# Two-layer graph attention followed by a quantised feed-forward block

A Trainium2 kernel in raw Bass, and a series of changes to it. Each change is traced through the code, then its result is given.

`one_neighbour` runs one instruction stream per engine inside an `nc.Block`: on PE, Scalar and Vector a prologue, `body(0)`, a `Fori` over the middle groups and a final `body(G - 1)`, with four row tiles of 128 per group and 16 tiles in all. Vector finds the largest entry of each row of `X`, Pool looks those indices up once more in `idx_dram` and gathers context rows by the result, and PE, Scalar and Vector compute two attention layers whose result Pool adds into `X`. The feed-forward weights arrive as FP32 pieces in six `raw` slots, are rounded into the two halves of `w16` by Scalar or Pool, and are clipped by Vector into `wq`; activations are quantised per row and pass through the double-buffered `xqT`, `hid` and `hqT`. Counting semaphores order the engines, a `Chain` orders dependent Vector instructions, and PSUM tensors such as `ps_1`, `ps_2` and `ps_g` are reused under those counts.

## The kernel

This version passes the check below. Parts that the changes do not touch are left out, as marked.

~~~python
import concourse.bass as bass
from concourse import mybir
from contextlib import ExitStack
FP32 = mybir.dt.float32
FP16 = mybir.dt.float16
BF16 = mybir.dt.bfloat16
ALU = mybir.AluOpType
ACT = mybir.ActivationFunctionType
AX = mybir.AxisListType
P = 128
G, N, F_IN = 4, 512, 128
H, F_OUT = 8, 64
D = H * F_OUT
FF = 2048
RT = N // P
NT = G * RT
KD = D // P
KF = FF // P
FC = FF // D
HK = KF // 2
LRELU_ALPHA = 0.2
MASK_VAL = -10000000000.0
EPS = 1e-5
QMAX = 127.0
QMIN_SCALE = 1e-5
ROUND16 = 1536.0
class Chain:
    def __init__(self, eng, sem, base=0):
        self.eng, self.sem, self.base, self.n = eng, sem, base, 0
    def __call__(self, ins):
        self.add(ins)
        self.eng.wait_ge(self.sem, self.base + self.n)
    def add(self, ins):
        self.n += 1
        ins.then_inc(self.sem, 1)
def general_attention(nc, A, x2, ident, sb, pb, sem):
    x_v = A["x"].rearrange("g (t p) d -> g p t d", p=P)
# ... lines 38 to 41 left out
    W = [sb("gp_gat_w0", [P, 1, D], FP32), sb("gp_gat_w1", [P, KD, D], FP32)]
# ... lines 43 to 64 left out
    t_dram = nc.dram_tensor("t_scratch", [H, N], FP32)
# ... lines 66 to 78 left out
    KC = [1, KD]
    TPL = H * RT
    with nc.Block() as block:
        @block.sync
        def _(sp):
# ... lines 84 to 89 left out
            with sp.Fori(0, G) as g:
                sp.wait_ge(x2_ready, 1 + g)
                sp.dma_start(xg[:], x_v[bass.ds(g, 1)].rearrange("o p t d -> (o p) t d")).then_inc(x_in, 16)
                sp.dma_start(ctxT[:, 0, :], A["ctxT"][bass.ds(g, 1)].rearrange("o f n -> (o f) n")).then_inc(x_in, 16)
                for l in range(2):
                    sp.wait_ge(st_ready, 2 * g + l + 1)
# ... lines 96 to 106 left out
        def _(pe):
# ... lines 108 to 110 left out
            with pe.Fori(0, G) as g:
                pe.wait_ge(x_in, 32 * g + 32)
                for l in range(2):
                    XT = ctxT if l == 0 else hT
# ... lines 115 to 142 left out
                    with pe.Fori(0, H) as h:
                        pe.wait_ge(feat_ready, 12 * g + (RT if l == 0 else 3 * RT))
                        for t in range(RT):
                            k = t % 2
# ... lines 147 to 167 left out
        def _(act):
            act.sem_inc(p_ready, 1)
            act.sem_inc(pT_ready, 1)
            with act.Fori(0, G) as g:
                for l in range(2):
# ... lines 173 to 177 left out
                    for t in range(RT):
                        act.wait_ge(feat_mm, base + (0 if l == 0 else 2 * RT) + t + 1)
                        nc.scalar.copy(feat[:, t, :], psA[t % 2][:]).then_inc(feat_ready, 1)
                    with act.Fori(0, H) as h:
# ... lines 182 to 199 left out
        def _(dve):
# ... lines 201 to 215 left out
            with dve.Fori(0, G) as g:
                link = Chain(dve, chain, before + g * per_all)
                dve.wait_ge(x_in, 32 * g + 32)
                for t in range(RT):
                    link.add(nc.vector.bn_stats(st[:, t, :], xg[:, t, :]))
# ... lines 221 to 233 left out
                for l in range(2):
# ... lines 235 to 263 left out
                    dve.wait_ge(o_ready, 1 + (2 * g + l + 1) * TPL)
                    nc.vector.tensor_scalar(feat[:], o[:], 0.0, None, ALU.min).then_inc(m_ready, 1)
                    dve.wait_ge(elu_e, 2 * g + l + 1)
                    link(nc.vector.scalar_tensor_tensor(
# ... lines 268 to 274 left out
def feed_forward(nc, A, x2, wq, wdeq, ident16, sb, pb, sem):
# ... lines 276 to 306 left out
    with nc.Block() as block:
# ... lines 308 to 324 left out
            def transpose_x(g2, i2, n, first=False):
                pe.wait_ge(xq, g2 + 1)
                if not first:
                    pe.wait_ge(xqT_ready, n)
                for c in range(KD):
                    last = nc.tensor.transpose(ps_x[:, c * P:(c + 1) * P], q16_t(g2, i2)[:, c * P:(c + 1) * P], ident16[:])
                last.then_inc(xT, 1)
# ... lines 332 to 336 left out
            def hidden(n, j, first=False):
                pe.wait_ge(xqT_ready, n + 1)
                for c in range(FC):
                    if not (first and c < 2):
                        pe.wait_ge(silu, FC * n + c - 1)
                    for kc in range(KD):
                        last = nc.tensor.matmul(ps_1[c % 2][:], xqT[:, j, kc, :], w1q[:, kc, c * D:(c + 1) * D],
                                                start=(kc == 0), stop=(kc == KD - 1))
                    last.then_inc(f1, 1)
# ... lines 346 to 388 left out
        def _(act):
            def copy_xT(n, j, first=False):
                act.wait_ge(xT, n + 1)
                if not first:
                    act.wait_ge(f1, FC * (n - 1))
                nc.scalar.activation(xqT[:, j].rearrange("p c n -> p (c n)"), ps_x[:], ACT.Copy,
                                     bias=-ROUND16).then_inc(xqT_ready, 1)
            def silus(n, i, g, j, first=False):
                if i == 0:
                    act.wait_ge(xdq_ready, g + 1)
                if not first:
                    act.wait_ge(hq, n - 1)
                for c in range(FC):
                    act.wait_ge(f1, FC * n + c + 1)
                    nc.scalar.activation(hid[:, j, c * D:(c + 1) * D], ps_1[c % 2][:], ACT.Silu,
                                         scale=xdq[:, i:i + 1]).then_inc(silu, 1)
            def copy_hT(n, j):
                act.wait_ge(hT, 2 * n + 1)
                if not (isinstance(n, int) and n < 2):
                    act.wait_ge(f2, n - 1)
                nc.scalar.activation(hqT[:, j, 0:HK].rearrange("p c n -> p (c n)"), ps_h[0][:], ACT.Copy,
                                     bias=-ROUND16).then_inc(hqT_a, 1)
# ... lines 411 to 431 left out
        def _(dve):
            def dequant_x():
                nc.vector.tensor_scalar(xdq[:], xan[:], wdeq[:, 0:1], None, ALU.mult).then_inc(xdq_ready, 1)
            PER_X, PER_T = RT * 4 + 1 + 4, 4
            def prepare_x(g, link):
# ... lines 437 to 452 left out
                dve.wait_ge(chain, link.base + link.n)
                nc.vector.tensor_scalar(xve[:], xmv[:, :, 1], EPS, None, ALU.add).then_inc(xvar, 1)
                dve.wait_ge(xrstd, g + 1)
                link(nc.vector.tensor_tensor(xan[:], xam[:], xrs[:], ALU.mult))
# ... lines 457 to 465 left out
                last.then_inc(xq, 1)
            def round_h(n, j, link, first=False):
                dve.wait_ge(silu, FC * (n + 1))
                link(nc.vector.tensor_reduce(ham[:, j, 0:1], hid[:, j, :], AX.X, ALU.max, apply_absolute_value=True))
                link(nc.vector.tensor_scalar(ham[:, j, 1:2], ham[:, j, 0:1], QMIN_SCALE, 1.0 / QMAX, ALU.max, ALU.mult))
                link(nc.vector.reciprocal(ham[:, j, 2:3], ham[:, j, 1:2]))
                link(nc.vector.tensor_scalar(ham[:, j, 3:4], ham[:, j, 1:2], wdeq[:, 1:2], None, ALU.mult))
                if not first:
                    dve.wait_ge(hT, 2 * (n - 1))
                nc.vector.tensor_scalar(h16[:, j, :], hid[:, j, :], ham[:, j, 2:3], ROUND16,
                                        ALU.mult, ALU.add).then_inc(hq, 1)
            def copy_hT(n, j, first=False):
                dve.wait_ge(hT, 2 * n + 2)
                if not first:
                    dve.wait_ge(f2, n - 1)
                nc.vector.tensor_scalar(hqT[:, j, HK:KF].rearrange("p c n -> p (c n)"), ps_h[1][:], -ROUND16, None,
                                        ALU.add).then_inc(hqT_b, 1)
# ... lines 483 to 520 left out
            result(NT - 1, (NT - 1) % 2)
def wait(eng, sem, value):
    if not isinstance(value, int) or value > 0:
        eng.wait_ge(sem, value)
def at(tensor, i):
    if isinstance(i, int):
        return tensor[:, i]
    return tensor[:, bass.ds(i, 1)].rearrange("p o d -> p (o d)")
def one_neighbour(nc, A, wq, wdeq, ident, ident16, verdict, sb, pb, sem):
    NS = 6
    PC = FF
    X = sb("x_all", [P, NT, D], FP32)
    raw = sb("w_raw", [P, NS, PC], FP32)
    slot = [[0, 1, 2, 3], [4, 5, 0, 1]]
    w16 = sb("w_rounded", [P, 2, PC], FP16)
    wsums = sb("w_sums", [P, 2, KD], FP32)
# ... lines 537 to 551 left out
    E = sb("elu_exp", [P, 2, D], FP32)
# ... lines 553 to 579 left out
    HA = 4 * H
# ... lines 581 to 583 left out
    NSQ = 11 + HA
# ... lines 585 to 599 left out
    idx_dram = nc.dram_tensor("idx_scratch", [NT * P, 1], mybir.dt.uint32)
# ... lines 601 to 604 left out
    ff_v = [A["ff1"].rearrange("(c p) f -> p c f", p=P), A["ff2"].rearrange("(c p) d -> p c d", p=P)]
    names = ("id_set ones_set sel_set half_set chain summed wtotal scaled rounded pool_rounded wq_done idx_ready "
             "b1_ready yT_mm yT_cp h0_mm e0 h0_done g1_mm e1 g1_done sq_done x2_done xvar xrstd xq xdq_ready "
             "xT xqT_ready f1 silu hq hTt hqT_a hqT_b f2 outr asq_done norm_sq norm_ready n_mm pow_in pow_out "
             "c_ready warmed c_mm v_in v_mm verdict_ready pow2_in pow2_out").split()
    S = {n: sem("s_" + n) for n in names}
    (id_set, ones_set, sel_set, half_set, chain, summed, wtotal, scaled, rounded, pool_rounded, wq_done, idx_ready,
     b1_ready, yT_mm, yT_cp, h0_mm, e0, h0_done, g1_mm, e1, g1_done, sq_done, x2_done, xvar, xrstd, xq, xdq_ready,
     xT, xqT_ready, f1, silu, hq, hTt, hqT_a, hqT_b, f2, outr, asq_done, norm_sq, norm_ready, n_mm, pow_in, pow_out,
     c_ready, warmed, c_mm, v_in, v_mm, verdict_ready, pow2_in, pow2_out) = (S[n] for n in names)
    x_in = [sem(f"s_x_in{g}") for g in range(G)]
    ff_in = [[sem(f"s_ff_in{i}_{c}") for c in range(KD)] for i in range(2)]
    w0_in, w1_in, b_in, ctx_in, row_in = (sem(f"s_{n}") for n in ("w0_in", "w1_in", "b_in", "ctx_in", "row_in"))
    idx_out, cg_in = [sem("s_idx_out0"), sem("s_idx_out")], sem("s_cg_in")
    idx2_in = [sem(f"s_idx2_in{t}") for t in range(RT)]
    stored = [sem(f"s_stored{i}") for i in range(2)]
    def store_places(eng, g):
        eng.dma_start(idx_v[:, g, :], idx[:, g * RT:(g + 1) * RT, :].rearrange("p t o -> p (t o)")).then_inc(idx_out[min(g, 1)], 16)
    def first_banks(g):
        if isinstance(g, int) and g == 0:
            return ps_1[0], [ps_g[1], ps_1[1], ps_g[0], ps_1[0]]
        return ps_g[0], [ps_g[1], ps_g[0], ps_g[1], ps_g[0]]
    with nc.Block() as block:
        @block.sync
        def _(sp):
            def load_x(g):
                sp.dma_start(X[:, g * RT:(g + 1) * RT, :].rearrange("p t d -> p (t d)"), x_v[:, g, :]).then_inc(x_in[g], 16)
            def load_piece(i, c):
                dst, src = raw[:, slot[i][c], :], ff_v[i]
                n = KD if i == 0 else KF
                src = src[:, c * n // KD:(c + 1) * n // KD, :].rearrange("p c f -> p (c f)") if i == 0 else \
                    src[:, c * n // KD:(c + 1) * n // KD, :]
                if i:
                    dst = dst.rearrange("p (c f) -> p c f", f=D)
                sp.dma_start(dst, src).then_inc(ff_in[i][c], 16)
            load_x(0)
            sp.dma_start(w0[:], A["w0"]).then_inc(w0_in, 16)
            sp.dma_start(b0T[:], A["b0T"]).then_inc(b_in, 16)
            sp.dma_start(b1[:], A["b"][1].partition_broadcast(96)).then_inc(b_in, 16)
            load_piece(0, 0)
            sp.wait_ge(x_in[0], 16)
            load_piece(0, 1)
            sp.wait_ge(idx_out[0], 16)
            load_x(1)
            sp.wait_ge(idx2_in[RT - 1], 16)
            load_piece(0, 2)
            sp.wait_ge(cg_in, 16 * RT)
            load_piece(0, 3)
            sp.dma_start(w1[:], A["w1"].rearrange("(c p) d -> p c d", p=P)).then_inc(w1_in, 16)
            sp.wait_ge(ff_in[0][3], 16)
            load_x(2)
            sp.wait_ge(w1_in, 16)
            load_piece(1, 0)
            sp.wait_ge(x_in[2], 16)
            load_piece(1, 1)
            for c in range(2, KD):
                sp.wait_ge(rounded, c - 1)
                sp.wait_ge(ff_in[1][c - 2], 16)
                load_piece(1, c)
            sp.wait_ge(ff_in[1][2], 16)
            load_x(3)
            sp.wait_ge(rounded, 3)
            sp.dma_start(raw[:, 2, :].rearrange("p (t f) -> p t f", f=F_IN),
                         A["ctx"].rearrange("g (t p) f -> p (g t) f", p=P)).then_inc(ctx_in, 16)
            sp.wait_ge(rounded, KD + 1)
            sp.dma_start(a_rows, A["a_rows"]).then_inc(row_in, 16)
            with sp.Fori(0, G) as g:
# ... lines 672 to 678 left out
        def _(pool):
# ... lines 680 to 687 left out
            pool.wait_ge(half_set, 1)
            def second_places(g):
                if g:
                    pool.wait_ge(idx_ready, RT * (g + 1))
                    store_places(pool, g)
                    pool.wait_ge(idx_out[1], 16 * g)
                else:
                    pool.wait_ge(idx_out[0], 16)
                for t in range(RT):
                    n = RT * g + t
                    nc.gpsimd.indirect_dma_start(
                        out=idx2[:, n, :], out_offset=None, in_=idx_dram.ap(),
                        in_offset=bass.IndirectOffsetOnAxis(ap=idx[:, n, :], axis=0)).then_inc(idx2_in[t], 16)
            def gather(g):
                wait(pool, yT_mm, g)
                for t in range(RT):
                    pool.wait_ge(idx2_in[t], 16 * (g + 1))
                    nc.gpsimd.indirect_dma_start(
                        out=cg[:, t, :], out_offset=None, in_=ctx_rows,
                        in_offset=bass.IndirectOffsetOnAxis(ap=idx2[:, RT * g + t, :], axis=0)).then_inc(cg_in, 16)
            def add_x(n, j):
                pool.wait_ge(g1_done, n + 1)
                x = at(X, n)
                nc.gpsimd.tensor_tensor(x, x, gb[:, j, :], ALU.add).then_inc(x2_done, 1)
            def root(m):
                pool.wait_ge(xvar, m + 1)
                nc.gpsimd.tensor_tensor(xrs[:], xve[:], nhalf[:], ALU.pow).then_inc(xrstd, 1)
            second_places(0)
            gather(0)
            second_places(1)
            gather(1)
            for g in range(G):
                for t in range(RT):
                    if t == 2:
                        root(2 * g)
                    add_x(RT * g + t, t % 2)
                if g == 0:
                    pool.wait_ge(scaled, 2)
                    for c in (1, 3):
                        if c == 3:
                            root(1)
                        pool.wait_ge(wq_done, KD + c - 1)
                        nc.gpsimd.tensor_scalar(w16[:, 1, :], raw[:, slot[1][c], :], wscale[:, 1:2], ROUND16,
                                                ALU.mult, ALU.add).then_inc(pool_rounded, 1)
                if g == 1:
                    second_places(2)
                    gather(2)
                if g:
                    root(2 * g + 1)
                if g == 1:
                    second_places(3)
                    gather(3)
            pool.wait_ge(sq_done, NT)
            nc.gpsimd.tensor_scalar(rms[:], sumsq[:], 1.0 / N, EPS, ALU.mult, ALU.add).then_inc(pow2_in, 1)
            pool.wait_ge(pow2_in, 1)
# ... lines 743 to 746 left out
        def _(pe):
            def weight_total(i):
                pe.wait_ge(summed, 2 * i + 2)
                nc.tensor.matmul(ps_2[:, i:i + 1], ones[:], wsum[:, i:i + 1], start=True, stop=True).then_inc(wtotal, 1)
            def gat_transpose(g):
                wait(pe, g1_done, RT * g)
                pe.wait_ge(cg_in, 16 * RT * (g + 1))
                for t in range(RT):
                    last = nc.tensor.transpose(first_banks(g)[0][:, t * P:(t + 1) * P], cg[:, t, :], ident[:])
                last.then_inc(yT_mm, 1)
            def gat_first(g, pieces=range(KD)):
                for c in pieces:
                    if c == 0:
                        pe.wait_ge(yT_cp, g + 1)
                    if c >= 2 and not (isinstance(g, int) and g == 0):
                        pe.wait_ge(h0_done, KD * g + c - 1)
                    nc.tensor.matmul(first_banks(g)[1][c][:], w0[:, c * P:(c + 1) * P], yT[:],
                                     start=True, stop=True).then_inc(h0_mm, 1)
            def gat_second(g, tiles):
                for t in tiles:
                    if t == 0:
                        pe.wait_ge(h0_done, KD * (g + 1))
                    if t >= 2:
                        pe.wait_ge(g1_done, RT * g + t - 1)
                    ps = ps_g[(t + 1) % 2]
                    nc.tensor.matmul(ps[:], sel[:], b1p[:], start=True, stop=False)
                    for c in range(KD):
                        last = nc.tensor.matmul(ps[:], hT[:, c, t * P:(t + 1) * P], w1[:, c, :],
                                                start=False, stop=(c == KD - 1))
                    last.then_inc(g1_mm, 1)
            def transpose_x(n, i):
                if i % 2 == 0:
                    pe.wait_ge(xq, n // 2 + 1 if isinstance(n, int) else (n - i) // 2 + i // 2 + 1)
                wait(pe, xqT_ready, n)
                for c in range(KD):
                    last = nc.tensor.transpose(ps_x[:, c * P:(c + 1) * P],
                                               q16[:, i // 2, i % 2, c * P:(c + 1) * P], ident16[:])
                last.then_inc(xT, 1)
            w1q = wq[0][:].rearrange("p (c f) -> p c f", c=KD)
            w2q = wq[1][:].rearrange("p (c d) -> p c d", c=KF)
            def hidden(n, j):
                pe.wait_ge(xqT_ready, n + 1)
                if isinstance(n, int) and n == 0:
                    pe.wait_ge(h0_done, KD)
                for c in range(FC):
                    wait(pe, silu, FC * n + c - 1)
                    for kc in range(KD):
                        last = nc.tensor.matmul(ps_1[c % 2][:], xqT[:, j, kc, :], w1q[:, kc, c * D:(c + 1) * D],
                                                start=(kc == 0), stop=(kc == KD - 1))
                    last.then_inc(f1, 1)
# ... lines 797 to 803 left out
                                                   ident16[:])
                    last.then_inc(hTt, 1)
            def project(n, j, part):
                if part == 0:
                    wait(pe, outr, n)
                pe.wait_ge((hqT_a, hqT_b)[part], n + 1)
                if isinstance(n, int) and n == 0 and part == 0:
                    pe.wait_ge(wq_done, 2 * KD)
                for kc in range(part * HK, (part + 1) * HK):
                    last = nc.tensor.matmul(ps_2[:], hqT[:, j, kc, :], w2q[:, kc, :],
                                            start=(kc == 0), stop=(kc == KF - 1))
                if part == 1:
                    last.then_inc(f2, 1)
            def body(g, gat=True, final=False):
                for i in range(RT):
                    n = RT * g + i
                    transpose_h(n, i % 2)
                    if not (final and i == RT - 1):
                        hidden(n + 1, (i + 1) % 2)
                    if gat and i == 0:
                        gat_transpose(g + 1)
                        gat_first(g + 1, (0, 1))
                    if gat and i in (1, 2):
                        gat_second(g + 1, (2 * i - 2, 2 * i - 1))
                    if final and i == 2:
                        spread_bound()
                    project(n, i % 2, 0)
                    if final and i == RT - 1:
                        slack_row()
                    project(n, i % 2, 1)
                    if not (final and i >= 2):
                        transpose_x(n + 2, (i + 2) % RT)
                    if gat and i == 0:
                        gat_first(g + 1, (2, 3))
                    if final and i == 0:
                        norm_sums()
            def norm_sums():
                pe.wait_ge(norm_ready, 1)
                nc.tensor.matmul(ps_g[0][0:1, 0:10], ones[:, 0:1], norms[:, 1:11], start=True, stop=True)
                nc.tensor.transpose(ps_g[1][0:1, 0:P], norms[:, 0:1], ident[:])
                nc.tensor.transpose(ps_g[1][0:1, P:P + HA], asq[:], ident[0:HA, 0:HA]).then_inc(n_mm, 1)
            def spread_bound():
                pe.wait_ge(c_ready, 1)
                nc.tensor.matmul(ps_g[0][:, 16:17], ones[0:1, :], small[0:1, 8:9], start=True, stop=True).then_inc(c_mm, 1)
            def slack_row():
                pe.wait_ge(v_in, 1)
                nc.tensor.transpose(ps_g[1][0:1, 0:P], slack[:], ident[:]).then_inc(v_mm, 1)
            pe.wait_ge(id_set, 4)
            pe.wait_ge(ones_set, 1)
            pe.wait_ge(w0_in, 16)
            gat_transpose(0)
            gat_first(0)
            pe.wait_ge(w1_in, 16)
            pe.wait_ge(sel_set, 1)
            pe.wait_ge(b1_ready, 1)
            gat_second(0, (0,))
            weight_total(0)
            gat_second(0, (1, 2, 3))
            transpose_x(0, 0)
            transpose_x(1, 1)
            weight_total(1)
            pe.wait_ge(wq_done, KD)
            hidden(0, 0)
            pe.wait_ge(scaled, 2)
            body(0)
            with pe.Fori(1, G - 1) as g:
                body(g)
            body(G - 1, gat=False, final=True)
        @block.scalar
        def _(act):
            def sum_piece(i, c):
                act.wait_ge(ff_in[i][c], 16)
                wait(act, asq_done, KD * i + c)
                nc.scalar.activation(hid[:, 1, :], raw[:, slot[i][c], :], ACT.Abs,
                                     accum_out=wsums[:, i, c:c + 1]).then_inc(asq_done, 1)
            def round_piece(i, c):
                n = KD * i + c
                wait(act, wq_done, n - 1)
                nc.scalar.activation(w16[:, c % 2, :], raw[:, slot[i][c], :], ACT.Copy, scale=wscale[:, i:i + 1],
                                     bias=ROUND16).then_inc(rounded, 1)
            def copy_yT(g):
                act.wait_ge(yT_mm, g + 1)
                wait(act, h0_mm, KD * g)
                nc.scalar.copy(yT[:], first_banks(g)[0][:]).then_inc(yT_cp, 1)
            def gat_first(g, pieces=range(KD)):
                for c in pieces:
                    act.wait_ge(h0_mm, KD * g + c + 1)
                    if isinstance(g, int) and g == 0 and c >= 2:
                        act.wait_ge(h0_done, c - 1)
                    nc.scalar.activation(E[:, (c + 1) % 2, :], first_banks(g)[1][c][:], ACT.Exp,
                                         bias=b0T[:, c:c + 1]).then_inc(e0, 1)
            def warm_silu():
                nc.scalar.activation(warm[0:1, 1:2], warm[0:1, 0:1], ACT.Silu).then_inc(warmed, 1)
            def gat_second(g, tiles):
                for t in tiles:
                    act.wait_ge(g1_mm, RT * g + t + 1)
                    nc.scalar.activation(E[:, (t + 1) % 2, :], ps_g[(t + 1) % 2][:], ACT.Exp).then_inc(e1, 1)
            def squares(g, tiles=range(RT)):
                act.wait_ge(x_in[g], 16)
                for t in tiles:
                    n = RT * g + t
                    wait(act, sq_done, n)
                    nc.scalar.activation(junk[:], X[:, n, :], ACT.Square,
                                         accum_out=sumsq[:, n:n + 1]).then_inc(sq_done, 1)
            def copy_xT(n, j):
                act.wait_ge(xT, n + 1)
                wait(act, f1, FC * (n - 1))
                nc.scalar.activation(xqT[:, j].rearrange("p c n -> p (c n)"), ps_x[:], ACT.Copy,
                                     bias=-ROUND16).then_inc(xqT_ready, 1)
            def silus(n, i):
                if i % 2 == 0:
                    act.wait_ge(xdq_ready, (n - i) // 2 + i // 2 + 1)
                wait(act, hq, n - 1)
                for c in range(FC):
                    act.wait_ge(f1, FC * n + c + 1)
                    nc.scalar.activation(hid[:, i % 2, c * D:(c + 1) * D], ps_1[c % 2][:], ACT.Silu,
                                         scale=xdq[:, i // 2, i % 2:i % 2 + 1]).then_inc(silu, 1)
            def copy_hT(n, j):
                act.wait_ge(hTt, 2 * n + 1)
                wait(act, f2, n - 1)
                nc.scalar.activation(hqT[:, j, 0:HK].rearrange("p c n -> p (c n)"), ps_h[0][:], ACT.Copy,
                                     bias=-ROUND16).then_inc(hqT_a, 1)
            def body(g, gat=True, final=False, between=()):
                for i in range(RT):
                    n = RT * g + i
                    copy_hT(n, i % 2)
                    if not (final and i == RT - 1):
                        silus(n + 1, (i + 1) % RT)
                    if i < len(between):
                        between[i]()
                    if gat and i == 0:
                        copy_yT(g + 1)
                        gat_first(g + 1, (0, 1))
                    if gat and i in (1, 2):
                        gat_second(g + 1, (2 * i - 2, 2 * i - 1))
                    if gat and i > 0 and i < 3:
                        act.wait_ge(warmed, 3 * g + i + 2)
                        warm_silu()
                    if not (final and i >= 2):
                        copy_xT(n + 2, i % 2)
                    if gat and i == 0:
                        gat_first(g + 1, (2, 3))
                        act.wait_ge(warmed, 3 * g + i + 2)
                        warm_silu()
            def square(src, total):
                if len(src.shape) == 2:
                    out = junk[0:src.shape[0], 0:src.shape[1]]
                else:
                    out = junk[:, 0:src.shape[1] * src.shape[2]].rearrange("p (a b) -> p a b", b=src.shape[2])
                nc.scalar.activation(out, src, ACT.Square, accum_out=total).then_inc(norm_sq, 1)
# ... lines 954 to 970 left out
            def square_x():
                act.wait_ge(norm_sq, NT + 3 + H)
                squares(2)
                squares(3)
            act.wait_ge(id_set, 5)
            warm_silu()
            squares(0)
            act.wait_ge(idx_ready, RT)
            store_places(act, 0)
            sum_piece(0, 0)
            sum_piece(0, 1)
            squares(1)
            sum_piece(0, 2)
            copy_yT(0)
            act.wait_ge(b_in, 32)
            gat_first(0)
            sum_piece(0, 3)
            sum_piece(1, 0)
            gat_second(0, (0,))
            act.wait_ge(scaled, 1)
            round_piece(0, 0)
            round_piece(0, 1)
            gat_second(0, (1,))
            round_piece(0, 2)
            round_piece(0, 3)
            gat_second(0, (2,))
            sum_piece(1, 1)
            sum_piece(1, 2)
            gat_second(0, (3,))
            act.wait_ge(warmed, 1)
            warm_silu()
            sum_piece(1, 3)
            copy_xT(0, 0)
            copy_xT(1, 1)
            act.wait_ge(scaled, 2)
            round_piece(1, 0)
            silus(0, 0)
            round_piece(1, 2)
            body(0, between=(lambda: None, square_ctx, square_weights, square_x))
            with act.Fori(1, G - 1) as g:
                body(g)
            body(G - 1, gat=False, final=True)
        @block.vector
        def _(dve):
            def index(n):
                link(nc.vector.max(top[:, n, :], X[:, n, :]))
                link(nc.vector.max_index(place[:, n % 2, :], top[:, n, :], X[:, n, :]))
                nc.vector.tensor_scalar(idx[:, n, :], place[:, n % 2, 0:1], float(N - 1), float(n // RT * N),
                                        ALU.min, ALU.add).then_inc(idx_ready, 1)
            def split_b1():
                dve.wait_ge(b_in, 32)
                link(nc.vector.memset(sel[:], 0.0))
                for k in range(3):
                    last = nc.vector.memset(sel[32 * k:32 * k + 1, :], 1.0)
                last.then_inc(sel_set, 1)
                link(nc.vector.tensor_copy(b1h[:, 0, :], b1[:]))
                link(nc.vector.tensor_tensor(b1r[:, 0, :], b1[:], b1h[:, 0, :], ALU.subtract))
                link(nc.vector.tensor_copy(b1h[:, 1, :], b1r[:, 0, :]))
                link(nc.vector.tensor_tensor(b1r[:, 1, :], b1r[:, 0, :], b1h[:, 1, :], ALU.subtract))
                link(nc.vector.tensor_copy(b1p[0:32, :], b1[0:32, :]))
                link(nc.vector.tensor_copy(b1p[32:64, :], b1r[32:64, 0, :]))
                nc.vector.tensor_copy(b1p[64:96, :], b1r[64:96, 1, :]).then_inc(b1_ready, 1)
            def weight_sum(i):
                dve.wait_ge(asq_done, KD * (i + 1))
                nc.vector.tensor_reduce(wsum[:, i:i + 1], wsums[:, i, :], AX.X, ALU.add).then_inc(summed, 2)
            def weight_scale(i):
                dve.wait_ge(wtotal, i + 1)
                link(nc.vector.tensor_scalar(wdeq[:, i:i + 1], ps_2[:, i:i + 1], 1.0 / (D * FF), QMIN_SCALE,
                                             ALU.mult, ALU.max))
                nc.vector.reciprocal(wscale[:, i:i + 1], wdeq[:, i:i + 1]).then_inc(scaled, 1)
            def clip_piece(i, c):
                if i and c % 2:
                    dve.wait_ge(pool_rounded, c // 2 + 1)
                else:
                    dve.wait_ge(rounded, KD + c // 2 + 1 if i else c + 1)
                link(nc.vector.tensor_scalar(w16[:, c % 2, :], w16[:, c % 2, :], ROUND16 - 1, ROUND16 + 1,
                                             ALU.max, ALU.min))
                nc.vector.tensor_scalar(wq[i][:, c * PC:(c + 1) * PC], w16[:, c % 2, :], -ROUND16, None,
                                        ALU.add).then_inc(wq_done, 1)
            def gat_first(g):
                for c in range(KD):
                    k = (c + 1) % 2
                    ps = first_banks(g)[1][c]
                    dve.wait_ge(e0, KD * g + c + 1)
                    link(nc.vector.tensor_scalar(E[:, k, :], E[:, k, :], 1.0, -1.0, ALU.min, ALU.add))
                    nc.vector.scalar_tensor_tensor(out=hT[:, c, :], in0=ps[:], scalar=b0T[:, c:c + 1],
                                                   in1=E[:, k, :], op0=ALU.add, op1=ALU.max).then_inc(h0_done, 1)
            def gat_second(g, tiles):
                for t in tiles:
                    n = RT * g + t
                    k = (t + 1) % 2
                    dve.wait_ge(e1, n + 1)
                    link(nc.vector.tensor_scalar(E[:, k, :], E[:, k, :], 1.0, -1.0, ALU.min, ALU.add))
                    wait(dve, x2_done, n - 1)
                    nc.vector.tensor_tensor(gb[:, t % 2, :], ps_g[k][:], E[:, k, :], ALU.max).then_inc(g1_done, 1)
            def statistics(g, q):
                dve.wait_ge(x2_done, RT * g + 2 * q + 2)
                for t in range(2):
                    link.add(nc.vector.bn_stats(xst[:, t, :], at(X, RT * g + 2 * q + t)))
                dve.wait_ge(chain, link.base + link.n)
                link.add(nc.vector.memset(rest[:], 0.0))
                for t in range(2):
                    link.add(nc.vector.bn_aggr(xmv[:, t, :], xst[:, t, :]))
                dve.wait_ge(chain, link.base + link.n)
                nc.vector.tensor_scalar(xve[:], xmv[:, :, 1], EPS, None, ALU.add).then_inc(xvar, 1)
                for t in range(2):
                    link.add(nc.vector.tensor_scalar(xc[:, t, :], at(X, RT * g + 2 * q + t), xmv[:, t, 0:1], None,
                                                     ALU.subtract))
                dve.wait_ge(chain, link.base + link.n)
                link(nc.vector.tensor_reduce(xam[:], xc[:], AX.X, ALU.max, apply_absolute_value=True))
            def round_x(g, q):
                dve.wait_ge(xrstd, 2 * g + q + 1)
                link(nc.vector.tensor_tensor(xan[:], xam[:], xrs[:], ALU.mult))
                link(nc.vector.tensor_scalar(xan[:], xan[:], QMIN_SCALE, 1.0 / QMAX, ALU.max, ALU.mult))
                link(nc.vector.reciprocal(xiv[:], xan[:]))
                link(nc.vector.tensor_tensor(xA[:], xiv[:], xrs[:], ALU.mult))
                wait(dve, silu, FC * (RT * (g - 1) + 2 * q + 2))
                nc.vector.tensor_scalar(xdq[:, q, :], xan[:], wdeq[:, 0:1], None, ALU.mult).then_inc(xdq_ready, 1)
                for t in range(2):
                    last = nc.vector.tensor_scalar(q16[:, q, t, :], xc[:, t, :], xA[:, t:t + 1], ROUND16,
                                                   ALU.mult, ALU.add)
                last.then_inc(xq, 1)
            def round_h(n, j):
                for c in range(FC):
                    dve.wait_ge(silu, FC * n + c + 1)
                    link.add(nc.vector.tensor_reduce(hmx[:, c:c + 1], hid[:, j, c * D:(c + 1) * D], AX.X, ALU.max,
                                                     apply_absolute_value=True))
                dve.wait_ge(chain, link.base + link.n)
                link(nc.vector.tensor_reduce(ham[:, j, 0:1], hmx[:], AX.X, ALU.max))
                link(nc.vector.tensor_scalar(ham[:, j, 1:2], ham[:, j, 0:1], QMIN_SCALE, 1.0 / QMAX, ALU.max, ALU.mult))
                link(nc.vector.reciprocal(ham[:, j, 2:3], ham[:, j, 1:2]))
                wait(dve, hTt, 2 * (n - 1))
                nc.vector.tensor_scalar(h16[:, j, :], hid[:, j, :], ham[:, j, 2:3], ROUND16,
                                        ALU.mult, ALU.add).then_inc(hq, 1)
            def copy_hT(n, j):
                dve.wait_ge(hTt, 2 * n + 2)
                wait(dve, f2, n - 1)
                nc.vector.tensor_scalar(hqT[:, j, HK:KF].rearrange("p c n -> p (c n)"), ps_h[1][:], -ROUND16, None,
                                        ALU.add).then_inc(hqT_b, 1)
# ... lines 1110 to 1115 left out
            def body(g, gat=True, final=False, between=()):
                for i in range(RT):
                    n = RT * g + i
                    if not (isinstance(n, int) and n == 0):
                        result(n - 1, (i - 1) % 2)
                    copy_hT(n, i % 2)
                    if not (final and i == RT - 1):
                        round_h(n + 1, (i + 1) % 2)
                    if isinstance(n, int) and n == 0:
                        round_x(0, 1)
                    if gat and i == 0:
                        gat_first(g + 1)
                    if gat and i in (1, 2):
                        gat_second(g + 1, (2 * i - 2, 2 * i - 1))
                    if gat and i in (1, 3):
                        statistics(g + 1, i // 2)
                        round_x(g + 1, i // 2)
                    if i < len(between):
                        between[i]()
            def norm_rows():
                dve.wait_ge(norm_sq, NT + 3 + H)
                nc.vector.tensor_reduce(norms[:, 0:1], rown[:], AX.X, ALU.max).then_inc(norm_ready, 1)
# ... lines 1138 to 1168 left out
                link(nc.vector.tensor_tensor(far[:, 1, :], far[:, 1, :], far[:, 0, :], ALU.subtract))
                nc.vector.tensor_reduce(slack[:], far[:, 1, :], AX.X, ALU.min).then_inc(v_in, 1)
            link = Chain(dve, chain)
            link.add(nc.vector.memset(ones[:], 1.0))
            dve.wait_ge(chain, link.n)
            dve.sem_inc(ones_set, 1)
            dve.wait_ge(x_in[0], 16)
            for t in range(RT):
                index(t)
            split_b1()
            dve.wait_ge(x_in[1], 16)
            for t in range(RT):
                index(RT + t)
            dve.wait_ge(w0_in, 16)
            gat_first(0)
            weight_sum(0)
            dve.wait_ge(x_in[2], 16)
            for t in range(3):
                index(2 * RT + t)
            weight_scale(0)
            gat_second(0, (0,))
            clip_piece(0, 0)
            clip_piece(0, 1)
            gat_second(0, (1,))
            clip_piece(0, 2)
            statistics(0, 0)
            gat_second(0, (2,))
            clip_piece(0, 3)
            round_x(0, 0)
            weight_sum(1)
            gat_second(0, (3,))
            weight_scale(1)
            statistics(0, 1)
            round_h(0, 0)
            for c in range(KD):
                clip_piece(1, c)
            def index_rest(i):
                for n in ((), (11, 12), (13, 14), (15,))[i]:
                    if n == 3 * RT:
                        dve.wait_ge(x_in[3], 16)
                    index(n)
            body(0, between=[lambda i=i: index_rest(i) for i in range(RT)])
            norm_rows()
            base = link.n
            per_g = RT * (FC + 4) + KD + RT + 2 * (2 + 1 + 2 + 2 + 1) + 2 * 4
            with dve.Fori(1, G - 1) as g:
                link = Chain(dve, chain, base + (g - 1) * per_g)
                body(g)
                assert link.n == per_g, (link.n, per_g)
            link = Chain(dve, chain, base + (G - 2) * per_g)
            body(G - 1, gat=False, final=True, between=(squared_norms, bound, row_slack))
            dve.wait_ge(v_mm, 1)
            link(nc.vector.tensor_reduce(small[:, 9:10], ps_g[1][0:1, 0:P], AX.X, ALU.min))
            nc.vector.tensor_scalar(verdict[:], small[:, 9:10], 0.0, None, ALU.is_gt).then_inc(verdict_ready, 1)
            result(NT - 1, (NT - 1) % 2)
            dve.wait_ge(verdict_ready, 1)
def attention_and_feed_forward(nc, A):
    with ExitStack() as ctx:
        def scope(c):
            return (lambda n, s, d: c.enter_context(nc.sbuf_tensor(n, s, d)),
                    lambda n, s, d: c.enter_context(nc.psum_tensor(n, s, d)),
                    lambda n: c.enter_context(nc.semaphore(n)))
# ... lines 1231 to 1245 left out
def kernel(**inputs):
# ... lines 1247 to 1266 left out
    ap = {k: nc.dram_tensor(f"in_{k}", v.shape, mybir.dt.from_np(v.dtype), kind="ExternalInput").ap()
          for k, v in arrays.items()}
    out = nc.dram_tensor("out_0", (G, N, D), FP32, kind="ExternalOutput").ap()
    A = dict(ap, out=out, a=[[ap["as0"], ap["an0"]], [ap["as1"], ap["an1"]]], b=[ap["b0"], ap["b1"]])
# ... lines 1271 to 1274 left out
~~~

## The check

Each version is built for the chip and then run in the instruction-level simulator with its race detector on. The run must end, and the outputs must be finite and agree with the reference within bounds. A version can fail by a data race (a PSUM bank conflict among them), a semaphore race, a deadlock, NaN or inf, wrong values, a read of memory that it has not written, or a refusal by the build. The simulator fills memory that was never written with NaN and refuses most reads of bytes that still belong to an earlier tile.

## Change 1, to the kernel above

~~~diff
--- before.py
+++ after.py
@@ -652,16 +652,16 @@
             load_piece(0, 3)
             sp.dma_start(w1[:], A["w1"].rearrange("(c p) d -> p c d", p=P)).then_inc(w1_in, 16)
             sp.wait_ge(ff_in[0][3], 16)
-            load_x(2)
+            load_piece(1, 0)
             sp.wait_ge(w1_in, 16)
-            load_piece(1, 0)
-            sp.wait_ge(x_in[2], 16)
             load_piece(1, 1)
             for c in range(2, KD):
                 sp.wait_ge(rounded, c - 1)
                 sp.wait_ge(ff_in[1][c - 2], 16)
                 load_piece(1, c)
             sp.wait_ge(ff_in[1][2], 16)
+            load_x(2)
+            sp.wait_ge(ff_in[1][3], 16)
             load_x(3)
             sp.wait_ge(rounded, 3)
             sp.dma_start(raw[:, 2, :].rearrange("p (t f) -> p t f", f=F_IN),
@@ -937,13 +937,13 @@
                     if gat and i in (1, 2):
                         gat_second(g + 1, (2 * i - 2, 2 * i - 1))
                     if gat and i > 0 and i < 3:
-                        act.wait_ge(warmed, 3 * g + i + 2)
+                        act.wait_ge(warmed, 3 * g + i + 1)
                         warm_silu()
                     if not (final and i >= 2):
                         copy_xT(n + 2, i % 2)
                     if gat and i == 0:
                         gat_first(g + 1, (2, 3))
-                        act.wait_ge(warmed, 3 * g + i + 2)
+                        act.wait_ge(warmed, 3 * g + i + 1)
                         warm_silu()
             def square(src, total):
                 if len(src.shape) == 2:
@@ -977,15 +977,13 @@
             squares(0)
             act.wait_ge(idx_ready, RT)
             store_places(act, 0)
-            sum_piece(0, 0)
-            sum_piece(0, 1)
-            squares(1)
-            sum_piece(0, 2)
+            for c in range(KD - 1):
+                sum_piece(0, c)
             copy_yT(0)
             act.wait_ge(b_in, 32)
             gat_first(0)
-            sum_piece(0, 3)
-            sum_piece(1, 0)
+            for n in range(KD - 1, KD + 2):
+                sum_piece(n // KD, n % KD)
             gat_second(0, (0,))
             act.wait_ge(scaled, 1)
             round_piece(0, 0)
@@ -994,18 +992,16 @@
             round_piece(0, 2)
             round_piece(0, 3)
             gat_second(0, (2,))
-            sum_piece(1, 1)
             sum_piece(1, 2)
             gat_second(0, (3,))
-            act.wait_ge(warmed, 1)
-            warm_silu()
             sum_piece(1, 3)
             copy_xT(0, 0)
             copy_xT(1, 1)
+            silus(0, 0)
             act.wait_ge(scaled, 2)
             round_piece(1, 0)
-            silus(0, 0)
             round_piece(1, 2)
+            squares(1)
             body(0, between=(lambda: None, square_ctx, square_weights, square_x))
             with act.Fori(1, G - 1) as g:
                 body(g)
@@ -1039,10 +1035,7 @@
                                              ALU.mult, ALU.max))
                 nc.vector.reciprocal(wscale[:, i:i + 1], wdeq[:, i:i + 1]).then_inc(scaled, 1)
             def clip_piece(i, c):
-                if i and c % 2:
-                    dve.wait_ge(pool_rounded, c // 2 + 1)
-                else:
-                    dve.wait_ge(rounded, KD + c // 2 + 1 if i else c + 1)
+                dve.wait_ge(rounded, KD * i + c + 1)
                 link(nc.vector.tensor_scalar(w16[:, c % 2, :], w16[:, c % 2, :], ROUND16 - 1, ROUND16 + 1,
                                              ALU.max, ALU.min))
                 nc.vector.tensor_scalar(wq[i][:, c * PC:(c + 1) * PC], w16[:, c % 2, :], -ROUND16, None,
@@ -1121,8 +1114,6 @@
                     copy_hT(n, i % 2)
                     if not (final and i == RT - 1):
                         round_h(n + 1, (i + 1) % 2)
-                    if isinstance(n, int) and n == 0:
-                        round_x(0, 1)
                     if gat and i == 0:
                         gat_first(g + 1)
                     if gat and i in (1, 2):
@@ -1182,9 +1173,6 @@
             dve.wait_ge(w0_in, 16)
             gat_first(0)
             weight_sum(0)
-            dve.wait_ge(x_in[2], 16)
-            for t in range(3):
-                index(2 * RT + t)
             weight_scale(0)
             gat_second(0, (0,))
             clip_piece(0, 0)
@@ -1202,8 +1190,9 @@
             round_h(0, 0)
             for c in range(KD):
                 clip_piece(1, c)
+            dve.wait_ge(x_in[2], 16)
             def index_rest(i):
-                for n in ((), (11, 12), (13, 14), (15,))[i]:
+                for n in ((8,), (9, 10), (11, 12, 13), (14, 15))[i]:
                     if n == 3 * RT:
                         dve.wait_ge(x_in[3], 16)
                     index(n)
~~~

The change moves the load of `X` group 2 behind the `ff2` pieces, reorders the Scalar prologue and the index work, makes `clip_piece` wait on `rounded` alone, and drops the `round_x(0, 1)` call in `body`. Two things are to be checked: whether every count of `rounded` that `clip_piece` awaits is reached, and whether `xq` and `q16` cover every tile that `transpose_x` reads.

`rounded` is raised only by Scalar's `round_piece`, called six times: the four `ff1` pieces, `round_piece(1, 0)` and `round_piece(1, 2)`. Pieces 1 and 3 of `ff2` are rounded into `w16[:, 1, :]` by Pool, which counts them in `pool_rounded`. `dve.wait_ge(rounded, KD * i + c + 1)` asks for 6 at `clip_piece(1, 1)`. The sixth count comes from `round_piece(1, 2)`, which writes `w16[:, 0, :]` after `wq_done` of 5. Vector's earlier waits on Pool, `x2_done` of 4 and `xrstd` of 1, are met by Pool instructions ahead of its rounding. Vector therefore reads `w16[:, 1, :]` with nothing placing that read after Pool's write, which is a data race.

`clip_piece(1, 2)` would next ask for 7, a count that never comes. For `xq`, `transpose_x(2, 2)` awaits 2, yet group 0 keeps only `round_x(0, 0)`, so `q16[:, 1]` is unwritten for tiles 2 and 3. That transpose follows `project` and its wait for `2 * KD` pieces, hence every `clip_piece`. Both further faults lie behind `clip_piece(1, 1)`, so the race is met first.

Verdict: it fails with a data race.

Result: the version failed with a data race.

~~~text
RaceCondition: Single-core race (core 0)
READ(w_rounded) without proper synchronization with prior op WRITE(w_rounded) which is Pool instruction #35, but this READ is only synchronized with Pool instructions through #34.
Prior Instruction I-216 :  PL TensorScalarPtr wait:S[s_wq_done]>=4 out=[dt.float16@w_rounded_set+2048:[[4096, 128], [1, 2048]]] in=[dt.float32@w_raw_set+10240:[[12288, 128], [1, 2048]], dt.float32@w_scale_set+1:[[2, 128], [1, 1]], 1536] op0=AluOpType.mult reverse0=False op1=AluOpType.add reverse1=False apply_transpose=False is_tensor_scalar_addr=False is_scalar_tensor_tensor=False is_tensor_tensor_scan=False negate_second_output=False  update:S[s_pool_rounded]++1
[cut]
~~~

## Change 2, to the kernel above

~~~diff
--- before.py
+++ after.py
@@ -652,16 +652,16 @@
             load_piece(0, 3)
             sp.dma_start(w1[:], A["w1"].rearrange("(c p) d -> p c d", p=P)).then_inc(w1_in, 16)
             sp.wait_ge(ff_in[0][3], 16)
-            load_x(2)
+            load_piece(1, 0)
             sp.wait_ge(w1_in, 16)
-            load_piece(1, 0)
-            sp.wait_ge(x_in[2], 16)
             load_piece(1, 1)
             for c in range(2, KD):
                 sp.wait_ge(rounded, c - 1)
                 sp.wait_ge(ff_in[1][c - 2], 16)
                 load_piece(1, c)
             sp.wait_ge(ff_in[1][2], 16)
+            load_x(2)
+            sp.wait_ge(ff_in[1][3], 16)
             load_x(3)
             sp.wait_ge(rounded, 3)
             sp.dma_start(raw[:, 2, :].rearrange("p (t f) -> p t f", f=F_IN),
@@ -937,13 +937,13 @@
                     if gat and i in (1, 2):
                         gat_second(g + 1, (2 * i - 2, 2 * i - 1))
                     if gat and i > 0 and i < 3:
-                        act.wait_ge(warmed, 3 * g + i + 2)
+                        act.wait_ge(warmed, 3 * g + i + 1)
                         warm_silu()
                     if not (final and i >= 2):
                         copy_xT(n + 2, i % 2)
                     if gat and i == 0:
                         gat_first(g + 1, (2, 3))
-                        act.wait_ge(warmed, 3 * g + i + 2)
+                        act.wait_ge(warmed, 3 * g + i + 1)
                         warm_silu()
             def square(src, total):
                 if len(src.shape) == 2:
@@ -977,15 +977,13 @@
             squares(0)
             act.wait_ge(idx_ready, RT)
             store_places(act, 0)
-            sum_piece(0, 0)
-            sum_piece(0, 1)
-            squares(1)
-            sum_piece(0, 2)
+            for c in range(KD - 1):
+                sum_piece(0, c)
             copy_yT(0)
             act.wait_ge(b_in, 32)
             gat_first(0)
-            sum_piece(0, 3)
-            sum_piece(1, 0)
+            for n in range(KD - 1, KD + 2):
+                sum_piece(n // KD, n % KD)
             gat_second(0, (0,))
             act.wait_ge(scaled, 1)
             round_piece(0, 0)
@@ -994,18 +992,16 @@
             round_piece(0, 2)
             round_piece(0, 3)
             gat_second(0, (2,))
-            sum_piece(1, 1)
             sum_piece(1, 2)
             gat_second(0, (3,))
-            act.wait_ge(warmed, 1)
-            warm_silu()
             sum_piece(1, 3)
             copy_xT(0, 0)
             copy_xT(1, 1)
+            silus(0, 0)
             act.wait_ge(scaled, 2)
             round_piece(1, 0)
-            silus(0, 0)
             round_piece(1, 2)
+            squares(1)
             body(0, between=(lambda: None, square_ctx, square_weights, square_x))
             with act.Fori(1, G - 1) as g:
                 body(g)
@@ -1182,9 +1178,6 @@
             dve.wait_ge(w0_in, 16)
             gat_first(0)
             weight_sum(0)
-            dve.wait_ge(x_in[2], 16)
-            for t in range(3):
-                index(2 * RT + t)
             weight_scale(0)
             gat_second(0, (0,))
             clip_piece(0, 0)
@@ -1202,8 +1195,9 @@
             round_h(0, 0)
             for c in range(KD):
                 clip_piece(1, c)
+            dve.wait_ge(x_in[2], 16)
             def index_rest(i):
-                for n in ((), (11, 12), (13, 14), (15,))[i]:
+                for n in ((8,), (9, 10), (11, 12, 13), (14, 15))[i]:
                     if n == 3 * RT:
                         dve.wait_ge(x_in[3], 16)
                     index(n)
~~~

The change moves the load of `X` group 2 behind the `ff2` pieces, defers indexing of that group into `body(0)`, reorders the Scalar prologue, and removes one `warm_silu` with its waits lowered by one. Two things are to be checked: whether every count of `warmed` awaited in `body` is reached, and whether `idx_ready` reaches what `second_places(2)` awaits without Vector first needing a later `root`.

Each `warm_silu` adds one to `warmed`. The prologue now calls it once, and a `body` with `gat` set calls it in passes 0, 1 and 2, so 1 + 3g calls precede `body(g)`. The awaited counts `3 * g + i + 1` are 3g + 1, 3g + 2 and 3g + 3. Those are exactly the calls already issued at each point, so every wait is reached and covers all earlier writes of `warm`.

`second_places(2)` awaits `idx_ready` of 12. The prologue's `index` calls give 8, and `index_rest` reaches tile 11 in pass 2 of `body(0)`. Until then Vector awaits at most `xrstd` of 3, in `round_x(1, 0)`; Pool issues `root(2)` before `add_x(6)`, ahead of `second_places(2)`. `root(3)` is awaited only in pass 3, so no circle closes.

The later `load_x(2)` and `load_x(3)` depend on `rounded` of 1 and 2. Those need `scaled` of 1 from `weight_scale(0)`, which stands ahead of `dve.wait_ge(x_in[2], 16)` on Vector, so both loads arrive. `squares(1)` still stands on Scalar ahead of `gat_second(1, (0, 1))`, whose `e1` leads to the `g1_done` of 5 that `add_x(4)` awaits, so it reads `X` before Pool adds into it.

Verdict: it passes the check.

Result: the version passed the check.

## Change 3, on top of change 2

~~~diff
--- before.py
+++ after.py
@@ -720,20 +720,18 @@
                 for t in range(RT):
                     if t == 2:
                         root(2 * g)
+                        if g == 1:
+                            second_places(2)
                     add_x(RT * g + t, t % 2)
                 if g == 0:
                     pool.wait_ge(scaled, 2)
                     for c in (1, 3):
-                        if c == 3:
-                            root(1)
                         pool.wait_ge(wq_done, KD + c - 1)
                         nc.gpsimd.tensor_scalar(w16[:, 1, :], raw[:, slot[1][c], :], wscale[:, 1:2], ROUND16,
                                                 ALU.mult, ALU.add).then_inc(pool_rounded, 1)
                 if g == 1:
-                    second_places(2)
                     gather(2)
-                if g:
-                    root(2 * g + 1)
+                root(2 * g + 1)
                 if g == 1:
                     second_places(3)
                     gather(3)
@@ -807,8 +805,6 @@
                 if part == 0:
                     wait(pe, outr, n)
                 pe.wait_ge((hqT_a, hqT_b)[part], n + 1)
-                if isinstance(n, int) and n == 0 and part == 0:
-                    pe.wait_ge(wq_done, 2 * KD)
                 for kc in range(part * HK, (part + 1) * HK):
                     last = nc.tensor.matmul(ps_2[:], hqT[:, j, kc, :], w2q[:, kc, :],
                                             start=(kc == 0), stop=(kc == KF - 1))
@@ -1000,8 +996,8 @@
             silus(0, 0)
             act.wait_ge(scaled, 2)
             round_piece(1, 0)
+            squares(1)
             round_piece(1, 2)
-            squares(1)
             body(0, between=(lambda: None, square_ctx, square_weights, square_x))
             with act.Fori(1, G - 1) as g:
                 body(g)
@@ -1026,10 +1022,9 @@
                 link(nc.vector.tensor_copy(b1p[0:32, :], b1[0:32, :]))
                 link(nc.vector.tensor_copy(b1p[32:64, :], b1r[32:64, 0, :]))
                 nc.vector.tensor_copy(b1p[64:96, :], b1r[64:96, 1, :]).then_inc(b1_ready, 1)
-            def weight_sum(i):
+            def weight_scale(i):
                 dve.wait_ge(asq_done, KD * (i + 1))
                 nc.vector.tensor_reduce(wsum[:, i:i + 1], wsums[:, i, :], AX.X, ALU.add).then_inc(summed, 2)
-            def weight_scale(i):
                 dve.wait_ge(wtotal, i + 1)
                 link(nc.vector.tensor_scalar(wdeq[:, i:i + 1], ps_2[:, i:i + 1], 1.0 / (D * FF), QMIN_SCALE,
                                              ALU.mult, ALU.max))
@@ -1177,7 +1172,6 @@
                 index(RT + t)
             dve.wait_ge(w0_in, 16)
             gat_first(0)
-            weight_sum(0)
             weight_scale(0)
             gat_second(0, (0,))
             clip_piece(0, 0)
@@ -1185,23 +1179,24 @@
             gat_second(0, (1,))
             clip_piece(0, 2)
             statistics(0, 0)
-            gat_second(0, (2,))
             clip_piece(0, 3)
             round_x(0, 0)
-            weight_sum(1)
-            gat_second(0, (3,))
             weight_scale(1)
+            gat_second(0, (2, 3))
+            round_h(0, 0)
+            clip_piece(1, 0)
+            clip_piece(1, 1)
             statistics(0, 1)
-            round_h(0, 0)
-            for c in range(KD):
-                clip_piece(1, c)
+            clip_piece(1, 2)
+            clip_piece(1, 3)
+            round_x(0, 1)
             dve.wait_ge(x_in[2], 16)
-            def index_rest(i):
-                for n in ((8,), (9, 10), (11, 12, 13), (14, 15))[i]:
-                    if n == 3 * RT:
-                        dve.wait_ge(x_in[3], 16)
-                    index(n)
-            body(0, between=[lambda i=i: index_rest(i) for i in range(RT)])
+            def index_rest(n):
+                index(n)
+                if n == 2 * RT + 2:
+                    dve.wait_ge(x_in[3], 16)
+                index(n + 1)
+            body(0, between=[lambda t=t: index_rest(2 * (RT + t)) for t in range(RT)])
             norm_rows()
             base = link.n
             per_g = RT * (FC + 4) + KD + RT + 2 * (2 + 1 + 2 + 2 + 1) + 2 * 4
~~~

The change issues `second_places(2)` earlier, moves `root(1)` behind the Pool rounding, reorders the Vector prologue with a `round_x(0, 1)` call there, and removes the `wq_done` wait in `project`. Two things are to be checked: whether the first `project` reads `wq[1]` only after every piece it uses is written, and whether `xq` and `xdq_ready` rise once per pair of tiles.

`project(0, 0, 0)` multiplies `kc` 0 to 7 at 512 columns each. `clip_piece(1, c)` writes 2048 columns, so `kc` 0 to 3 read piece 0 and `kc` 4 to 7 read piece 1. With n of 0, `wait(pe, outr, n)` waits for nothing, leaving `hqT_a` of 1 directly before the matmuls. Scalar's `copy_hT(0, 0)` gives it, behind `round_piece(1, 2)`, where n is 6 and `wait(act, wq_done, n - 1)` asks for 5. Five counts are the four `ff1` pieces and `clip_piece(1, 0)`. The sixth, from `clip_piece(1, 1)`, hangs on `pool_rounded`, and PE's other printed waits ahead (`scaled` of 2 and, in pass 0, `silu`, `xqT_ready`, `cg_in`, `yT_cp` and `g1_done` of 4) do not cover it. PE can read `kc` 4 before Vector has written it: a data race on `wq[1]`.

Each `round_x` raises `xq` and `xdq_ready` by one. The prologue makes both calls for group 0, and `body(0)` still calls `round_x(0, 1)`, giving three counts for two pairs. That second fault also rewrites `q16[:, 1]` beside `transpose_x(2, 2)`, which PE issues after `project(0, 0, 0)`, so the weight read is met first.

Verdict: it fails with a data race.

Result: the version failed with a data race.

~~~text
RaceCondition: Single-core race (core 0)
READ(w2q) without proper synchronization with prior op WRITE(w2q) which is DVE instruction #94, but this READ is only synchronized with DVE instructions through #92.
Prior Instruction I-1967 : DVE TensorScalarPtr wait:S[s_chain]>=59 out=[dt.bfloat16@w2q_set+2048:[[8192, 128], [1, 2048]]] in=[dt.float16@w_rounded_set+2048:[[4096, 128], [1, 2048]], -1536] op0=AluOpType.add reverse0=False op1=AluOpType.bypass reverse1=False apply_transpose=False is_tensor_scalar_addr=False is_scalar_tensor_tensor=False is_tensor_tensor_scan=False negate_second_output=False  update:S[s_wq_done]++1
[cut]
~~~

## Change 4, on top of change 2

~~~diff
--- before.py
+++ after.py
@@ -724,16 +724,12 @@
                 if g == 0:
                     pool.wait_ge(scaled, 2)
                     for c in (1, 3):
-                        if c == 3:
-                            root(1)
                         pool.wait_ge(wq_done, KD + c - 1)
                         nc.gpsimd.tensor_scalar(w16[:, 1, :], raw[:, slot[1][c], :], wscale[:, 1:2], ROUND16,
                                                 ALU.mult, ALU.add).then_inc(pool_rounded, 1)
                 if g == 1:
-                    second_places(2)
                     gather(2)
-                if g:
-                    root(2 * g + 1)
+                root(2 * g + 1)
                 if g == 1:
                     second_places(3)
                     gather(3)
@@ -807,8 +803,6 @@
                 if part == 0:
                     wait(pe, outr, n)
                 pe.wait_ge((hqT_a, hqT_b)[part], n + 1)
-                if isinstance(n, int) and n == 0 and part == 0:
-                    pe.wait_ge(wq_done, 2 * KD)
                 for kc in range(part * HK, (part + 1) * HK):
                     last = nc.tensor.matmul(ps_2[:], hqT[:, j, kc, :], w2q[:, kc, :],
                                             start=(kc == 0), stop=(kc == KF - 1))
@@ -1000,8 +994,8 @@
             silus(0, 0)
             act.wait_ge(scaled, 2)
             round_piece(1, 0)
+            squares(1)
             round_piece(1, 2)
-            squares(1)
             body(0, between=(lambda: None, square_ctx, square_weights, square_x))
             with act.Fori(1, G - 1) as g:
                 body(g)
@@ -1026,10 +1020,9 @@
                 link(nc.vector.tensor_copy(b1p[0:32, :], b1[0:32, :]))
                 link(nc.vector.tensor_copy(b1p[32:64, :], b1r[32:64, 0, :]))
                 nc.vector.tensor_copy(b1p[64:96, :], b1r[64:96, 1, :]).then_inc(b1_ready, 1)
-            def weight_sum(i):
+            def weight_scale(i):
                 dve.wait_ge(asq_done, KD * (i + 1))
                 nc.vector.tensor_reduce(wsum[:, i:i + 1], wsums[:, i, :], AX.X, ALU.add).then_inc(summed, 2)
-            def weight_scale(i):
                 dve.wait_ge(wtotal, i + 1)
                 link(nc.vector.tensor_scalar(wdeq[:, i:i + 1], ps_2[:, i:i + 1], 1.0 / (D * FF), QMIN_SCALE,
                                              ALU.mult, ALU.max))
@@ -1117,8 +1110,6 @@
                     copy_hT(n, i % 2)
                     if not (final and i == RT - 1):
                         round_h(n + 1, (i + 1) % 2)
-                    if isinstance(n, int) and n == 0:
-                        round_x(0, 1)
                     if gat and i == 0:
                         gat_first(g + 1)
                     if gat and i in (1, 2):
@@ -1177,7 +1168,6 @@
                 index(RT + t)
             dve.wait_ge(w0_in, 16)
             gat_first(0)
-            weight_sum(0)
             weight_scale(0)
             gat_second(0, (0,))
             clip_piece(0, 0)
@@ -1185,23 +1175,24 @@
             gat_second(0, (1,))
             clip_piece(0, 2)
             statistics(0, 0)
-            gat_second(0, (2,))
             clip_piece(0, 3)
             round_x(0, 0)
-            weight_sum(1)
-            gat_second(0, (3,))
             weight_scale(1)
+            gat_second(0, (2, 3))
+            round_h(0, 0)
+            clip_piece(1, 0)
+            clip_piece(1, 1)
             statistics(0, 1)
-            round_h(0, 0)
-            for c in range(KD):
-                clip_piece(1, c)
+            clip_piece(1, 2)
+            clip_piece(1, 3)
+            round_x(0, 1)
             dve.wait_ge(x_in[2], 16)
-            def index_rest(i):
-                for n in ((8,), (9, 10), (11, 12, 13), (14, 15))[i]:
-                    if n == 3 * RT:
-                        dve.wait_ge(x_in[3], 16)
-                    index(n)
-            body(0, between=[lambda i=i: index_rest(i) for i in range(RT)])
+            def index_rest(n):
+                index(n)
+                if n == 2 * RT + 2:
+                    dve.wait_ge(x_in[3], 16)
+                index(n + 1)
+            body(0, between=[lambda t=t: index_rest(2 * (RT + t)) for t in range(RT)])
             norm_rows()
             base = link.n
             per_g = RT * (FC + 4) + KD + RT + 2 * (2 + 1 + 2 + 2 + 1) + 2 * 4
~~~

The change reorders the Vector prologue, moves `round_x(0, 1)` there from `body`, puts `root(1)` behind the Pool rounding, and removes the Pool's `second_places(2)` call and the `wq_done` wait in `project`. Two things are to be checked: whether the first `project` reads `wq[1]` only after its pieces are written, and whether `idx2_in` reaches every count that `gather` awaits.

Vector's prologue now runs `round_h(0, 0)`, `clip_piece(1, 0)`, `clip_piece(1, 1)`, `statistics(0, 1)` and then the last two pieces. Each piece fills 2048 columns of `wq[1]` and adds one to `wq_done`, from 5 to 8. PE's first `project` part covers `kc` 0 to 7, columns 0 to 4095, hence pieces 0 and 1. Its remaining direct wait is `hqT_a` of 1, from Scalar's `copy_hT(0, 0)`. Scalar gets there past `round_piece(1, 2)`, which awaits `wq_done` of 5. That places piece 0 before the matmuls. Piece 1 needs Pool's rounding and then `clip_piece(1, 1)`, whose count of 6 stands in no wait on this path. The matmul at `kc` 4 thus reads columns Vector may still be writing, a data race.

`gather(2)` awaits `idx2_in[t]` of 48, but `second_places(0)` and `second_places(1)` give 32 and `second_places(3)` stands behind that gather. This second fault would stop Pool. It lies after `add_x(7)`, which needs `g1_done` of 8 and so PE's pass 2 of `body(0)`, while the racing matmul is in pass 0 and is met first.

Verdict: it fails with a data race.

Result: the version failed with a data race.

~~~text
RaceCondition: Single-core race (core 0)
READ(w2q) without proper synchronization with prior op WRITE(w2q) which is DVE instruction #94, but this READ is only synchronized with DVE instructions through #92.
Prior Instruction I-1952 : DVE TensorScalarPtr wait:S[s_chain]>=59 out=[dt.bfloat16@w2q_set+2048:[[8192, 128], [1, 2048]]] in=[dt.float16@w_rounded_set+2048:[[4096, 128], [1, 2048]], -1536] op0=AluOpType.add reverse0=False op1=AluOpType.bypass reverse1=False apply_transpose=False is_tensor_scalar_addr=False is_scalar_tensor_tensor=False is_tensor_tensor_scan=False negate_second_output=False  update:S[s_wq_done]++1
[cut]
~~~

## Change 5, to the kernel above

~~~diff
--- before.py
+++ after.py
@@ -527,6 +527,7 @@
         return tensor[:, i]
     return tensor[:, bass.ds(i, 1)].rearrange("p o d -> p (o d)")
 def one_neighbour(nc, A, wq, wdeq, ident, ident16, verdict, sb, pb, sem):
+    WARM_A, WARM_B, WARM_C, WARM_D = 12, 13, 24, 14
     NS = 6
     PC = FF
     X = sb("x_all", [P, NT, D], FP32)
@@ -612,7 +613,8 @@
      b1_ready, yT_mm, yT_cp, h0_mm, e0, h0_done, g1_mm, e1, g1_done, sq_done, x2_done, xvar, xrstd, xq, xdq_ready,
      xT, xqT_ready, f1, silu, hq, hTt, hqT_a, hqT_b, f2, outr, asq_done, norm_sq, norm_ready, n_mm, pow_in, pow_out,
      c_ready, warmed, c_mm, v_in, v_mm, verdict_ready, pow2_in, pow2_out) = (S[n] for n in names)
-    x_in = [sem(f"s_x_in{g}") for g in range(G)]
+    x_in = [None] + [sem(f"s_x_in{g}") for g in range(1, G)]
+    x_in0 = [sem(f"s_x_in0_{i}") for i in range(2)]
     ff_in = [[sem(f"s_ff_in{i}_{c}") for c in range(KD)] for i in range(2)]
     w0_in, w1_in, b_in, ctx_in, row_in = (sem(f"s_{n}") for n in ("w0_in", "w1_in", "b_in", "ctx_in", "row_in"))
     idx_out, cg_in = [sem("s_idx_out0"), sem("s_idx_out")], sem("s_cg_in")
@@ -637,12 +639,14 @@
                 if i:
                     dst = dst.rearrange("p (c f) -> p c f", f=D)
                 sp.dma_start(dst, src).then_inc(ff_in[i][c], 16)
-            load_x(0)
+            for t in (0, 2):
+                sp.dma_start(X[:, t:t + 2, :].rearrange("p t d -> p (t d)"),
+                             x_v[:, 0, t * D:(t + 2) * D]).then_inc(x_in0[t // 2], 16)
             sp.dma_start(w0[:], A["w0"]).then_inc(w0_in, 16)
             sp.dma_start(b0T[:], A["b0T"]).then_inc(b_in, 16)
             sp.dma_start(b1[:], A["b"][1].partition_broadcast(96)).then_inc(b_in, 16)
             load_piece(0, 0)
-            sp.wait_ge(x_in[0], 16)
+            sp.wait_ge(x_in0[1], 16)
             load_piece(0, 1)
             sp.wait_ge(idx_out[0], 16)
             load_x(1)
@@ -818,10 +822,11 @@
                 for i in range(RT):
                     n = RT * g + i
                     transpose_h(n, i % 2)
+                    if gat and i == 0:
+                        gat_transpose(g + 1)
                     if not (final and i == RT - 1):
                         hidden(n + 1, (i + 1) % 2)
                     if gat and i == 0:
-                        gat_transpose(g + 1)
                         gat_first(g + 1, (0, 1))
                     if gat and i in (1, 2):
                         gat_second(g + 1, (2 * i - 2, 2 * i - 1))
@@ -848,23 +853,32 @@
             def slack_row():
                 pe.wait_ge(v_in, 1)
                 nc.tensor.transpose(ps_g[1][0:1, 0:P], slack[:], ident[:]).then_inc(v_mm, 1)
+            def keep_clock(count):
+                for _ in range(count):
+                    nc.tensor.matmul(ps_2[:], sel[:], b1p[:], start=True, stop=True)
             pe.wait_ge(id_set, 4)
             pe.wait_ge(ones_set, 1)
+            pe.wait_ge(sel_set, 1)
+            pe.wait_ge(b1_ready, 1)
+            pe.wait_ge(idx2_in[RT - 1], 16)
+            keep_clock(WARM_A)
             pe.wait_ge(w0_in, 16)
             gat_transpose(0)
             gat_first(0)
+            keep_clock(WARM_B)
             pe.wait_ge(w1_in, 16)
-            pe.wait_ge(sel_set, 1)
-            pe.wait_ge(b1_ready, 1)
             gat_second(0, (0,))
             weight_total(0)
             gat_second(0, (1, 2, 3))
+            pe.wait_ge(scaled, 1)
+            keep_clock(WARM_C)
             transpose_x(0, 0)
             transpose_x(1, 1)
             weight_total(1)
             pe.wait_ge(wq_done, KD)
             hidden(0, 0)
             pe.wait_ge(scaled, 2)
+            keep_clock(WARM_D)
             body(0)
             with pe.Fori(1, G - 1) as g:
                 body(g)
@@ -899,7 +913,7 @@
                     act.wait_ge(g1_mm, RT * g + t + 1)
                     nc.scalar.activation(E[:, (t + 1) % 2, :], ps_g[(t + 1) % 2][:], ACT.Exp).then_inc(e1, 1)
             def squares(g, tiles=range(RT)):
-                act.wait_ge(x_in[g], 16)
+                act.wait_ge(x_in[g] if g else x_in0[1], 16)
                 for t in tiles:
                     n = RT * g + t
                     wait(act, sq_done, n)
@@ -937,7 +951,7 @@
                     if gat and i in (1, 2):
                         gat_second(g + 1, (2 * i - 2, 2 * i - 1))
                     if gat and i > 0 and i < 3:
-                        act.wait_ge(warmed, 3 * g + i + 2)
+                        act.wait_ge(warmed, 3 * g + i + 1)
                         warm_silu()
                     if not (final and i >= 2):
                         copy_xT(n + 2, i % 2)
@@ -1172,8 +1186,8 @@
             link.add(nc.vector.memset(ones[:], 1.0))
             dve.wait_ge(chain, link.n)
             dve.sem_inc(ones_set, 1)
-            dve.wait_ge(x_in[0], 16)
             for t in range(RT):
+                dve.wait_ge(x_in0[t // 2], 16)
                 index(t)
             split_b1()
             dve.wait_ge(x_in[1], 16)
~~~

The change splits the load of `X` group 0, adds `keep_clock` matmuls into `ps_2`, issues `gat_transpose` before `hidden` in `body`, and lowers one `warmed` wait by one. Two things are to be checked: whether `weight_scale` has read each `weight_total` column of `ps_2` before `keep_clock` overwrites it, and whether successive `warm_silu` writes to `warm` stay ordered.

The `WARM_A` and `WARM_B` matmuls precede `weight_total(0)`, when `ps_2` holds no total. `keep_clock(WARM_C)` stands behind `pe.wait_ge(scaled, 1)` and `keep_clock(WARM_D)` behind `pe.wait_ge(scaled, 2)`. `weight_scale` raises `scaled` with its `reciprocal`, after a `link` on the `tensor_scalar` that reads the column. Each total is read before it is overwritten, and `project` opens with `start=(kc == 0)`.

Before `body(g)` there are 2 + 3g `warm_silu` calls. Pass 0 awaits 3g + 2, all of them; passes 1 and 2 await one fewer than were issued. Between consecutive calls there, `silus` runs: its third activation awaits an `f1` from `hidden`, whose third chunk awaits the first activation's `silu`. Scalar's queue is strict FIFO in the Trainium skill's PSUM page, so that activation follows the earlier `warm_silu`.

`gat_transpose(g + 1)` awaits `g1_done` and `cg_in` counts that rest on the prologue or `body(g - 1)`, so it does not need the `hidden` now behind it. `squares(0)` awaits only `x_in0[1]`. Both loads span 128 partitions, hence all 16 DMA engines, and the Trainium skill's DMA page has an engine's increment land after its earlier writes, so tiles 0 and 1 are covered.

Verdict: it passes the check.

Result: the version passed the check.

## Change 6, on top of change 5

~~~diff
--- before.py
+++ after.py
@@ -941,17 +941,18 @@
                 for i in range(RT):
                     n = RT * g + i
                     copy_hT(n, i % 2)
+                    if gat and i == 0:
+                        copy_yT(g + 1)
                     if not (final and i == RT - 1):
                         silus(n + 1, (i + 1) % RT)
                     if i < len(between):
                         between[i]()
                     if gat and i == 0:
-                        copy_yT(g + 1)
                         gat_first(g + 1, (0, 1))
                     if gat and i in (1, 2):
                         gat_second(g + 1, (2 * i - 2, 2 * i - 1))
                     if gat and i > 0 and i < 3:
-                        act.wait_ge(warmed, 3 * g + i + 1)
+                        act.wait_ge(warmed, 3 * g + i + 2)
                         warm_silu()
                     if not (final and i >= 2):
                         copy_xT(n + 2, i % 2)
~~~

The change moves `copy_yT(g + 1)` ahead of `silus` in the Scalar `body` and raises the `warmed` wait for `i` of 1 and 2 by one. Two things are to be checked: whether each raised count of `warmed` is reached by earlier `warm_silu` calls, and whether `yT_mm` reaches the count `copy_yT` awaits without depending on the `silus` now behind it.

The prologue calls `warm_silu` twice and each `body` with `gat` set calls it three times, so 2 + 3g calls precede `body(g)`. Pass 0 awaits 3g + 2. Passes 1 and 2 now await `3 * g + i + 2`, that is 3g + 3 and 3g + 4, with exactly 3g + 3 and 3g + 4 calls issued before them. Every count is reached by earlier calls, and each write of `warm` follows all previous ones.

`copy_yT(g + 1)` awaits `yT_mm` of g + 2, raised by `gat_transpose(g + 1)`. In the version it starts from, PE issues that transpose before `hidden(n + 1, (i + 1) % 2)`. The `silus` behind the copy await `f1` from that same `hidden`, so they already depended on PE passing the transpose. `hidden` needs `silu` from those activations for its third chunk, but PE has issued the transpose by then, so no circle forms.

The copy's other wait, `h0_mm` of `KD * (g + 1)`, counts the four matmuls of `gat_first(g)`, issued in the prologue or in `body(g - 1)`, so the old `yT` has been consumed.

Verdict: it passes the check.

Result: the version passed the check.
